# A change to a kernel

A Trainium2 kernel in raw Bass. Each change is traced through the code before it is run; then its result is given, and at the end why.

## The inputs

From the reference program:

~~~python
kernel_name = 'mk_adaln_ffn_d2_seqx_r4_2b4a86'
~~~

The reference program's inputs, by name, type and shape:

~~~text
x: float32 [2, 1024, 256]
fside_16xSxS_0: float32 [16, 1024, 1024]
cond_64: float32 [2, 64]
mask_BxS_bk0: bool [2, 1024]
L0_cond_g_in: float32 [256]
L0_cond_null_attn_bias: float32 [16]
L0_cond_Wq: float32 [256, 1024]
L0_cond_Wkv: float32 [256, 128]
L0_cond_Wo: float32 [1024, 256]
L0_cond_g_out: float32 [256]
L0_ffn_norm_weight: float32 [256]
L0_ffn_router_weight: float32 [16, 256]
L0_ffn_router_bias: float32 [16]
L0_ffn_fc1_weight: float32 [16, 1024, 256]
L0_ffn_fc1_bias: float32 [16, 1024]
L0_ffn_fc2_weight: float32 [16, 256, 1024]
L0_ffn_fc2_bias: float32 [16, 256]
L1_cond_wt: float32 [8, 256]
L1_cond_wg: float32 [8, 64]
L1_cond_w_gate: float32 [8, 256, 128]
L1_cond_w_up: float32 [8, 256, 128]
L1_cond_w_down: float32 [8, 128, 256]
L1_cond_sw_gate: float32 [256, 256]
L1_cond_sw_up: float32 [256, 256]
L1_cond_sw_down: float32 [256, 256]
L1_ffn_w_router: float32 [256, 8]
L1_ffn_w1: float32 [8, 256, 1024]
L1_ffn_b1: float32 [8, 1024]
L1_ffn_w2: float32 [8, 1024, 256]
L1_ffn_b2: float32 [8, 256]
~~~

## The kernel

This version passes the check below. Parts that the changes do not touch are left out, as marked.

~~~python
from contextlib import ExitStack
import concourse.bass as bass
from concourse import mybir
P = 128
F32 = mybir.dt.float32
I32 = mybir.dt.int32
U32 = mybir.dt.uint32
U8 = mybir.dt.uint8
F32R = mybir.dt.float32r
HIGH = -4096
ALU = mybir.AluOpType
ACT = mybir.ActivationFunctionType
AX = mybir.AxisListType.X
ds = bass.ds
B, N, D = 2, 1024, 256
KD = D // P
T = B * N // P
QT = N // P
H, DH = 16, 64
E0, F0 = 16, 1024
FC = F0 // P
CAP = B * N // E0
E1, M1 = 8, 128
EG = E1 + 2
BLK = 2 * B * N // P + E1
ROW = D + E0
RING = 4
SUB = 96
NSUB = 3
WIDE = SUB * NSUB
WBLK = 2 * B * N // WIDE + E1
# ... lines 32 to 36 left out
CW = B * N // CPE
# ... lines 38 to 42 left out
def done(n):
    return n + 1
def moe_kernel(nc, x, bias, cond, condT, mask, g_in, null_bias, wq, wkv, wo, g_out, norm_w, rw, rb,
               w1, b1, w2, b2, wt, wg, wgate, wup, wdown, wr, v1, c1, v2, c2, out, upto="end"):
    with ExitStack() as ctx:
        def sem(name):
            return ctx.enter_context(nc.semaphore(name))
        def sb(name, shape, dt=F32, into=ctx):
            return into.enter_context(nc.sbuf_tensor(name, shape, dt))
        def ps(name, shape, into):
            return into.enter_context(nc.psum_tensor(name, shape, F32))
# ... lines 54 to 62 left out
        w1_sb = sb("w1_sb", [P, RING, KD, F0])
        w2_sb = sb("w2_sb", [P, RING, FC, D])
# ... lines 65 to 176 left out
        def live_tiles(eng, name, on_tile, on_keys=None, after=None):
# ... lines 178 to 180 left out
            with eng.Fori(0, B) as b:
                first = eng.value_load(start[0:1, ds(b, 1)], min_val=0, max_val=QT)
# ... lines 183 to 222 left out
                    def link(ins):
                        steps[0] += 1
                        ins.then_inc(moments, 1)
                        dve.wait_ge(moments, steps[0])
# ... lines 227 to 292 left out
        with ExitStack() as ph:
# ... lines 294 to 330 left out
            with nc.Block() as block:
# ... lines 332 to 348 left out
                def _(pool):
                    def keys(b, qt, kt, nq, nk):
# ... lines 351 to 358 left out
                        for g in range(4):
                            part = by_bank(bias_sb[:, ds(nk % 2, 1)].rearrange("p a h k -> p (a h) k"), g)
                            pool.tensor_tensor(part, part, repeat(comb[:], 4), ALU.add).then_inc(bias_ready, 1)
# ... lines 362 to 433 left out
                def _(act):
                    last = act.alloc_register("act_last")
# ... lines 436 to 440 left out
                    def columns(n):
                        act.wait_ge(row_turned, n + 1)
                        act.activation(col[:].rearrange("p k t -> p (k t)"), pT[:, 0, 0:D], ACT.Copy).then_inc(col_ready, 1)
# ... lines 444 to 457 left out
                    def keys(b, qt, kt, nq, nk):
# ... lines 459 to 463 left out
                        def keep(g):
                            act.wait_ge(t_done, nk * 4 + g + 1)
                            if g >= 2:
                                act.wait_ge(pv_done, done(nk * 4 + g - 1))
                            act.activation(PT[:, g % 2].rearrange("p h q -> p (h q)"), pT[:, g % 2], ACT.Copy).then_inc(pt_ready, 1)
# ... lines 469 to 474 left out
                    def after(b, qt, nq, nk):
                        act.wait_ge(ot_done, nq * 2 + 4)
                        act.activation(OT[:, FC // 2:FC].rearrange("p c q -> p (c q)"), pT[:, 1], ACT.Copy).then_inc(ot_high, 1)
# ... lines 478 to 485 left out
                def _(dve):
                    def moments_of(at, rows):
# ... lines 488 to 490 left out
                        dve.tensor_tensor(mv[:, 2:3], st6[:, 1:2], st6[:, 4:5], ALU.subtract).then_inc(f_step, 1)
# ... lines 492 to 497 left out
                    last = dve.alloc_register("dve_last")
# ... lines 499 to 502 left out
                    def norms(n, heads_done, keep):
# ... lines 504 to 512 left out
                        dve.tensor_scalar(yr[:], yr[:], mv[:, 0:1], mv[:, 7:8], ALU.subtract, ALU.mult).then_inc(f_step, 1)
# ... lines 514 to 538 left out
                    def keep():
                        tile = dve.snap(last)
                        dve.tensor_scalar(lg_all[:, ds(tile, 1)].rearrange("p a e -> p (a e)"), lgr[:], 1.0, None,
                                          ALU.mult).then_inc(lt_kept, 1)
                        dve.tensor_scalar(LT_all[:, ds(tile * P, P)], pT[0:E0, 0, 0:P], 1.0, None,
                                          ALU.mult).then_inc(q_done, 1)
# ... lines 545 to 550 left out
                    def keys(b, qt, kt, nq, nk):
# ... lines 552 to 597 left out
                        for half in range(2):
                            dve.wait_ge(pv_done, done(nk * 4 + 2 * half + 2))
                            mine = O[:, 8 * half:8 * half + 8].rearrange("p h d -> p (h d)")
                            dve.tensor_tensor(mine, mine, pO[:, half], ALU.add).then_inc(k_done, 1)
# ... lines 602 to 614 left out
        with ExitStack() as picked:
            b1_sb = sb("b1_sb", [P, E0, FC], into=picked)
            b2_sb = sb("b2_sb", [P, E0, D], into=picked)
            with ExitStack() as ph:
                top = sb("top", [P, 2, T], into=ph)
                chunk = sb("chunk", [P, 2, CW], into=ph)
# ... lines 621 to 642 left out
                soft, soft_exp, gates_out, step, e_in, chunk_in, lists_in, pe_step, c_step = [
                    sem(n) for n in ("soft", "soft_exp", "gates_out", "pick_step", "e_in", "chunk_in", "lists_in",
# ... lines 645 to 647 left out
                with nc.Block() as block:
                    @block.sync
                    def _(sp):
                        sp.dma_start(chunk[:, 0], LT[:].rearrange("e (c k) -> e c k", c=CPE)).then_inc(chunk_in, 16)
# ... lines 652 to 681 left out
                    def _(dve):
                        dve.tensor_reduce(top[:, 0], lg[:], AX, ALU.max).then_inc(soft, 1)
                        dve.wait_ge(soft, 1)
                        dve.tensor_tensor(lg[:], lg[:], bcast(top[:, 0], E0), ALU.subtract).then_inc(soft, 1)
# ... lines 686 to 695 left out
                        def link(ins):
                            put(ins)
                            dve.wait_ge(step, steps[0])
# ... lines 699 to 791 left out
            def expert_phase(tag, src, width, dst, out_width, gidx, sidx, gates, from_row, b1t, b2t, w1t, w2t,
                             experts, act_fn, counts):
                with ExitStack() as ph:
# ... lines 795 to 801 left out
                    pY = ps(tag + "pY", [P, 512], ph)
                    names = ("gathered", "turned", "xt_ready", "fc1_done", "gelu_done", "fc2_done", "y_read", "yg_ready",
                             "scattered", "gi_set", "si_set", "spare_set")
                    (gathered, turned, xt_ready, fc1_done, gelu_done, fc2_done, y_read, yg_ready, scattered, gi_set,
                     si_set, spare_set) = [sem(f"{tag}_{n}") for n in names]
                    def per_block(eng, name, body, begin=None):
                        if counts is None:
                            with eng.Fori(0, experts // RING) as r:
                                for u in range(RING):
                                    if begin:
                                        begin(r, RING * r + u, u)
                                    body(RING * r + u, RING * r + u, u)
                            return
                        nblk, _ = counts
                        reg = eng.alloc_register(f"{tag}_{name}")
                        eng.reg_mov(reg, 0)
                        with eng.Fori(0, experts // RING) as r:
                            for u in range(RING):
                                e = RING * r + u
                                if begin:
                                    begin(r, e, u)
                                n = eng.value_load(nblk[0:1, ds(e, 1)], min_val=0, max_val=B * N // P)
                                with eng.If(n > 0):
                                    with eng.Fori(0, n):
                                        body(eng.snap(reg), e, u)
                                        eng.reg_add(reg, reg, 1)
                    with nc.Block() as block:
                        @block.sync
                        def _(sp):
                            for s in (fc2_done, y_read, yg_ready):
                                sp.sem_inc(s, 1)
                            with sp.Fori(0, experts // RING - 1) as r:
                                for u in range(RING):
                                    if counts is None:
                                        sp.wait_ge(fc2_done, done(RING * r + u + 1))
                                    else:
                                        end = sp.value_load(counts[1][0:1, ds(RING * r + u, 1)], min_val=0, max_val=BLK)
                                        sp.wait_ge(fc2_done, done(end))
                                    load_expert_at(sp, w1t, w2t, RING * r + u + RING, u)
                        @block.gpsimd
                        def _(pool):
                            def gather(j, n):
                                pool.tensor_copy(gi[:], gidx[:, ds(j, 1)] if not isinstance(j, int) else gidx[:, j:j + 1]).then_inc(gi_set, 1)
# ... lines 845 to 854 left out
                            def body(j, e, u):
                                pool.wait_ge(turned, j + 2)
                                pool.wait_ge(xt_ready, j + 2)
                                pool.wait_ge(gathered, j * 16 + 32)
                                held_here(pool, 1)
                                gather(j + 2, 2)
                                pool.wait_ge(scattered, j * 16 + 16)
                                held_here(pool, 2)
                                pool.tensor_copy(si[:], sidx[:, ds(j, 1)]).then_inc(si_set, 1)
                                pool.wait_ge(yg_ready, done(j + 1))
                                pool.wait_ge(si_set, j + 1)
                                held_here(pool, 3)
                                pool.indirect_dma_start(dst, bass.IndirectOffsetOnAxis(ap=si[:], axis=0), yg[:], None,
                                                        compute_op=ALU.add).then_inc(scattered, 16)
                            per_block(pool, "pool", body)
                        @block.tensor
                        def _(pe):
# ... lines 872 to 877 left out
                            def begin(r, e, u):
                                pe.wait_ge(w_in[u], r * 32 + (w_round[0] + 1) * 32)
                            def body(j, e, u):
                                pe.wait_ge(xt_ready, j + 1)
                                for c in range(FC):
                                    for k in range(KD):
                                        ins = pe.matmul(pH[:, c // 4, (c % 4) * P:(c % 4 + 1) * P], w1_sb[:, u, k, c * P:(c + 1) * P],
                                                        XT[:, k], start=(k == 0), stop=(k == KD - 1))
                                    if c % 4 == 3:
                                        ins.then_inc(fc1_done, 1)
                                turn(j + 1)
                                pe.wait_ge(y_read, done(j))
                                for c in range(FC):
# ... lines 891 to 897 stand in the diff
                                act.wait_ge(fc2_done, done(j))
                                for c in range(FC):
                                    if c % 4 == 0:
                                        act.wait_ge(fc1_done, j * 2 + c // 4 + 1)
                                    act.activation(hT[:, c], pH[:, c // 4, (c % 4) * P:(c % 4 + 1) * P], act_fn,
                                                   bias=b1t[:, ds(e, 1), c]).then_inc(gelu_done, 1)
                            per_block(act, "act", body)
                        @block.vector
                        def _(dve):
# ... lines 907 to 916 left out
                            def body(j, e, u):
                                dve.wait_ge(fc1_done, j * 2 + 2)
                                column(j + 1)
                                dve.wait_ge(fc2_done, done(j + 1))
                                dve.wait_ge(yg_ready, done(j))
                                dve.tensor_tensor(yt[:], pY[:, 0:D], b2t[:, ds(e, 1)].rearrange("p a d -> p (a d)"), ALU.add).then_inc(y_read, 1)
                                dve.wait_ge(y_read, done(j + 1))
                                dve.wait_ge(scattered, j * 16 + 16)
                                gate = gates[:, ds(j, 1)]
                                if out_width > D:
                                    dve.tensor_scalar(yg[:, D:D + 1], gate, 1.0, None, ALU.mult)
                                dve.tensor_scalar(yg[:, 0:D], yt[:], gate, None, ALU.mult).then_inc(yg_ready, 1)
# ... lines 929 to 945 left out
        c2_sb = sb("c2_sb", [P, E1, KD], into=late)
        zpad = sb("zpad", [P, D], into=late)
        dense = ctx.enter_context(ExitStack())
        xc = sb("xc", [P, T, D], into=dense)
        late_const = sem("late_const")
        c_late = sem("c_late")
        acc1_set = sem("acc1_set")
        x_high, x_split, x_kept = sem("x_high"), sem("x_split"), sem("x_kept")
# ... lines 954 to 969 left out
        x1T = sb("x1T", [P, KD, B * N], into=dense)
        xparts = sb("xparts", [P, 2, KD, B * N], F32R, into=dense)
        NCH, CH = 4, 512
        STEPS = EG * NCH
# ... lines 974 to 988 stand in the diff
                self.lT = shared.lT if shared else sb(tag + "lT", [E1, 2, CH], into=ph)
                self.pt = shared.pt if shared else ps(tag + "pt", [P, 2, KD, 512], ph)
                self.pl, self.pb = banks[:, 0:2], banks[:, 2]
                self.row_ready, self.turned, self.low_ready, self.high_ready, self.lg_done, self.lt_ready, self.back = [
                    sem(tag + n) for n in ("row_ready", "turned", "low_ready", "high_ready", "lg_done", "lt_ready", "back")]
# ... lines 994 to 1029 left out
            def scalar(self, act, between=None):
                def keep(c):
                    act.wait_ge(self.lg_done, c + 1)
                    if c >= 2:
                        act.wait_ge(self.back, c - 1)
                    bias = 0.0 if self.cond_bias is None else self.cond_bias[:, c * CH // N:c * CH // N + 1]
                    act.activation(self.lT[:, c % 2], self.pl[0:E1, c % 2], ACT.Identity, bias=bias).then_inc(self.lt_ready, 1)
                for c in range(NCH):
                    act.wait_ge(self.turned, 2 * c + 1)
                    act.activation(x1T[:, 0, c * CH:(c + 1) * CH], self.pt[:, c % 2, 0], ACT.Copy).then_inc(self.low_ready, 1)
# ... lines 1040 to 1044 left out
            def vector_half(self, dve, c):
                dve.wait_ge(self.turned, 2 * c + 2)
                dve.tensor_copy(x1T[:, 1, c * CH:(c + 1) * CH], self.pt[:, c % 2, 1]).then_inc(self.high_ready, 1)
        with ExitStack() as ph:
            sums = sb("sums", [P, T, D + 1], into=ph)
# ... lines 1050 to 1059 left out
            y_out = sem("y_out")
            pc = low_banks[:, 3]
# ... lines 1062 to 1083 stand in the diff
            def gated_sync(sp):
                for u in range(RING):
# ... lines 1086 to 1149 stand in the diff
                dve.memset(xc[:], 0.0).then_inc(acc_done, 1)
                def hidden(s, at):
# ... lines 1152 to 1167 stand in the diff
                        ins = dve.scalar_tensor_tensor(xc[:, t], pY[:, c % 2, j // 2, (j % 2) * D:(j % 2 + 1) * D],
                                                       W[:, t, ds(e, 1)], xc[:, t], ALU.mult, ALU.add)
                    ins.then_inc(acc_done, 1)
                all_steps(dve, body)
# ... lines 1172 to 1179 stand in the diff
                    sp.dma_start(wr_sb[:], wr).then_inc(f_in, 16)
                    for c in range(NCH):
                        sp.dma_start(sums[:, TC * c:TC * c + TC],
                                     acc0[CH * c:CH * (c + 1), :].rearrange("(t p) d -> p t d", p=P)).then_inc(sums_in[c], 16)
                    sp.dma_start(c1_sb[:], c1).then_inc(c_late, 16)
                    sp.dma_start(c2_sb[:], c2).then_inc(c_late, 16)
# ... lines 1186 to 1195 left out
                    sp.wait_ge(acc_done, done(STEPS + 1))
# ... lines 1197 to 1199 left out
                def _(pool):
# ... lines 1201 to 1203 left out
                    pool.memset(W[:, :, E1:EG], 1.0).then_inc(late_const, 1)
                    for c in range(NCH):
                        at = slice(CH * c, CH * c + CH)
                        pool.wait_ge(x_high, c + 1)
                        pool.tensor_tensor(xparts[:, 1, :, at], x1T[:, :, at], xhigh[:, :, at], ALU.subtract).then_inc(x_split, 1)
                    gated_pool(pool)
                @block.vector
                def _(dve):
                    steps = [0]
                    def link(ins):
                        steps[0] += 1
                        ins.then_inc(f_step, 1)
                        dve.wait_ge(f_step, steps[0])
                    def columns(c):
# ... lines 1218 to 1221 left out
                        upper_bits(dve, xhigh[:, :, at], x1T[:, :, at]).then_inc(x_high, 1)
                    for c in range(NCH):
                        ts = slice(TC * c, TC * c + TC)
                        dve.wait_ge(sums_in[c], 16)
                        link(dve.tensor_scalar(den[:, 0, ts], sums[:, ts, D], 0.0, None, ALU.is_le))
                        link(dve.tensor_tensor(den[:, 0, ts], den[:, 0, ts], sums[:, ts, D], ALU.add))
                        link(dve.reciprocal(den[:, 1, ts], den[:, 0, ts]))
                        for t in range(TC * c, TC * c + TC):
                            dve.scalar_tensor_tensor(x_sb[:, t], sums[:, t, 0:D], den[:, 1, t:t + 1], x_sb[:, t],
                                                     ALU.mult, ALU.add).then_inc(route.row_ready, 1)
# ... lines 1232 to 1239 stand in the diff
                    dve.wait_ge(late_const, 3)
                    top_two(dve, link)
# ... lines 1242 to 1252 left out
                    dve.wait_ge(second.back, NCH)
                    link(dve.tensor_copy(lg[:].rearrange("p t e -> p (t e)"), second.pb[:, 0:T * E1]))
                @block.scalar
                def _(act):
                    act.wait_ge(cond_done, 1)
                    act.activation(cond_bias[:], pc[0:E1, 0:B], ACT.Copy).then_inc(cond_kept, 1)
                    act.wait_ge(cond_kept, 1)
                    def keep_high(c):
# ... lines 1261 to 1271 stand in the diff
                    second.scalar(act)
                @block.tensor
                def _(pe):
                    pe.wait_ge(f_in, 64)
                    pe.matmul(pc[0:E1, 0:B], wg_sb[:], cT[:], start=True, stop=True).then_inc(cond_done, 1)
                    route.tensor(pe, lambda c: pe.wait_ge(route.row_ready, TC * c + TC), lambda: None, lambda: None)
                    gated_tensor(pe)
                    def sums_are(s):
                        pe.wait_ge(acc_done, done(s + 2))
# ... lines 1281 to 1286 left out
        w1l = sb("w1l", [P, 2, KD, F0], F32R, into=late)
        w2h = sb("w2h", [P, 2, FC, D], F32R, into=late)
        w2l = sb("w2l", [P, 2, FC, D], F32R, into=late)
        w_hi, w_lo = sem("w_hi"), sem("w_lo")
        W_ROUND = E0 // RING
        def keep_high(act, e):
            act.wait_ge(w_in[e % RING], 32 * (W_ROUND + 1 + e // RING))
            act.activation(w1h[:, e % 2].rearrange("p k f -> p (k f)"),
# ... lines 1295 to 1307 stand in the diff
        gidx = sb("gidx", [SUB, COLS], U32, into=late)
        sidx = sb("sidx", [SUB, COLS], U32, into=late)
        nblk = sb("nblk", [1, E1], I32, into=late)
        with ExitStack() as ph:
            before = sb("before", [P, P], into=ph)
# ... lines 1313 to 1318 left out
            blocks = sb("blocks", [P, 4, E1], into=ph)
            at = sb("at", [P, 2, T], into=ph)
# ... lines 1321 to 1329 left out
            (h_const, h_step, h_exp, counted, a_ready, a_used) = [sem(f"h_{n}") for n in (
                "const", "step", "exp", "counted", "a_ready", "a_used")]
            m_ready = sem("h_m_ready")
            b_ready = sem("h_b_ready")
            g_ready = sem("h_g_ready")
            with nc.Block() as block:
                @block.gpsimd
                def _(pool):
# ... lines 1338 to 1340 left out
                              allow_small_or_imprecise_dtypes=True).then_inc(h_const, 1)
                    pool.iota(spare[:], pattern=[[0, COLS // NSUB], [SUB, NSUB]], base=B * N, channel_multiplier=1,
# ... lines 1343 to 1348 stand in the diff
                        for n in range(2):
                            pool.wait_ge(b_ready, 2 * c + n + 1)
# ... lines 1351 to 1353 left out
                def _(dve):
                    steps = [0]
                    def link(ins):
                        steps[0] += 1
                        ins.then_inc(h_step, 1)
                        dve.wait_ge(h_step, steps[0])
# ... lines 1360 to 1365 left out
                    for n in range(4):
                        a, b, w = n % 2, (n + 1) % 2, 1 << n
                        link(dve.tensor_copy(tot[:, b, 0:w], tot[:, a, 0:w]))
# ... lines 1369 to 1374 stand in the diff
                        link(dve.tensor_copy(blocks[:, b, 0:w], blocks[:, a, 0:w]))
                        link(dve.tensor_tensor(blocks[:, b, w:E1], blocks[:, a, w:E1], blocks[:, a, 0:E1 - w], ALU.add))
                    link(dve.tensor_copy(nblk[:], blocks[0:1, 3]))
                    link(dve.tensor_tensor(blocks[:, 3], blocks[:, 0], blocks[:, 3], ALU.subtract))
                    link(dve.tensor_scalar(blocks[:, 3], blocks[:, 3], float(WIDE), float(WIDE), ALU.mult, ALU.add))
                    link(dve.tensor_copy(slot[:, 0], blocks[:, 3]))
# ... lines 1381 to 1388 left out
                    link(dve.tensor_scalar(block_of[:], block_of[:], ROUND, ROUND, ALU.add, ALU.subtract))
                    link(dve.scalar_tensor_tensor(lanes[:], block_of[:], -float(SUB), at[:], ALU.mult, ALU.add))
                    cols = lane[:, 0:COLS]
                    for c in range(NCH):
                        ts = slice(TC * c, TC * c + TC)
                        for n in range(2):
# ... lines 1395 to 1400 stand in the diff
                    link(dve.tensor_scalar(empty[:], pM[0:SUB, 0:COLS], 0.0, None, ALU.is_equal))
                    link(dve.tensor_tensor(empty[:], empty[:], spare[:], ALU.mult))
# ... lines 1403 to 1416 left out
                def _(pe):
# ... lines 1418 to 1421 left out
                    for t in range(T):
                        if t % TC == 0:
                            pe.wait_ge(a_ready, 2 * (t // TC) + 2)
                            pe.wait_ge(g_ready, 2 * (t // TC) + 2)
# ... lines 1426 to 1431 left out
        with ExitStack() as ph:
# ... lines 1433 to 1438 left out
            yT = sb("nyT", [P, KD, WIDE], into=ph)
# ... lines 1440 to 1444 left out
            pY = ps("npY", [P, 2, 512], ph)
            (gathered, turned, xh_ready, x_ready, fc1_done, gelu_done, hh_ready, h_ready, fc2_done, y_biased, y_turned,
             yg_ready, scattered, gi_set, si_set, y_zero) = [sem(f"n_{n}") for n in (
                 "gathered", "turned", "xh_ready", "x_ready", "fc1_done", "gelu_done", "hh_ready", "h_ready", "fc2_done",
                 "y_biased", "y_turned", "yg_ready", "scattered", "gi_set", "si_set", "y_zero")]
            def per_block(eng, name, body, begin=None):
# ... lines 1451 to 1462 stand in the diff
                @block.sync
                def _(sp):
                    sp.sem_inc(gelu_done, FC)
                    for s in (fc2_done, y_biased):
                        sp.sem_inc(s, 1)
                    for e in range(E1 - RING):
                        sp.wait_ge(w_lo, 2 * e + 2)
                        load_expert(sp, v1, v2, e + RING, e)
                @block.gpsimd
                def _(pool):
# ... lines 1473 to 1490 left out
                    pool.dma_start(held[:, 1:2], ones[:, 0:1]).then_inc(scattered, 16)
                    pool.wait_ge(scattered, 16)
# ... lines 1493 to 1499 stand in the diff
                        held_here(pool, 1)
                        gather(j + 2)
                    scatter(per_block(pool, "pool", body))
                @block.tensor
                def _(pe):
# ... lines 1505 to 1511 left out
                    def turn_back(j):
                        pe.wait_ge(y_biased, j + 1)
                        for s in range(NSUB):
                            for k in range(KD):
                                ins = pe.transpose(pX[0:SUB, s // 2, (s % 2) * D + k * P:(s % 2) * D + (k + 1) * P],
                                                   yT[:, k, s * SUB:(s + 1) * SUB], ident[:])
# ... lines 1518 to 1528 stand in the diff
                                turn_back(j)
                            pe.wait_ge(gelu_done, j * FC + c + 5)
                            for k in range(KD):
                                at = slice(c * P, (c + 1) * P)
                                pe.matmul(pH[:, c % 4, 0:WIDE], w1l[:, u, k, at], xh[:, k], start=(k == 0), stop=False)
                                pe.matmul(pH[:, c % 4, 0:WIDE], w1h[:, u, k, at], xl[:, k], start=False, stop=False)
# ... lines 1535 to 1538 left out
                        for c in range(FC):
                            if c % 2 == 0:
                                pe.wait_ge(h_ready, j * (FC // 2) + c // 2 + 1)
                            for k in range(KD):
                                at = slice(k * P, (k + 1) * P)
                                pe.matmul(pY[:, k, 0:WIDE], w2l[:, u, c, at], hh[:, c], start=(c == 0), stop=False)
# ... lines 1545 to 1551 stand in the diff
                def _(act):
                    def columns(j):
# ... lines 1554 to 1573 stand in the diff
                        dve.wait_ge(xh_ready, j + 1)
                        dve.tensor_tensor(xl[:], pX[:, :, 0:WIDE], xh[:], ALU.subtract).then_inc(x_ready, 1)
                    def gated(j):
                        dve.wait_ge(y_turned, j + 1)
                        dve.wait_ge(scattered, j * (16 * NSUB) + 16)
                        for s in range(NSUB):
                            ins = dve.tensor_scalar(yg[:, s], pX[0:SUB, s // 2, (s % 2) * D:(s % 2 + 1) * D],
# ... lines 1581 to 1594 stand in the diff
                            two = slice(2 * p, 2 * p + 2)
                            dve.wait_ge(gelu_done, j * FC + 2 * p + 2 + FC)
                            dve.tensor_copy(hh[:, two], h[:, two]).then_inc(hh_ready, 1)
# ... lines 1598 to 1604 stand in the diff
            @block.sync
            def _(sp):
# ... lines 1607 to 1643 left out
~~~

## The check

Each version is built for the chip and then run in the instruction-level simulator with its race detector on. The run must end, and the outputs must be finite and agree with the reference within bounds. A version can fail by a data race, a semaphore race, a deadlock, NaN or inf, wrong values, a read of memory that it has not written, or a refusal by the build. The simulator fills memory that was never written with NaN and refuses most reads of bytes that still belong to an earlier tile.

## Change 1, to the kernel above

~~~diff
--- before.py
+++ after.py
@@ -891,7 +891,7 @@
                                     pe.wait_ge(gelu_done, j * FC + c + 1)
                                     ins = pe.matmul(pY[:, 0:D], hT[:, c], w2_sb[:, u, c], start=(c == 0), stop=(c == FC - 1))
                                 ins.then_inc(fc2_done, 1)
-                            per_block(pe, "pe", body, begin)
+                            per_block(pe, "pe", body)
                         @block.scalar
                         def _(act):
                             def body(j, e, u):
@@ -974,15 +974,16 @@
         TC = CH // P
         def upper_bits(eng, part, whole):
             return eng.tensor_scalar(part.bitcast(I32), whole.bitcast(I32), HIGH, None, ALU.bitwise_and)
-        gw = sb("gw", [P, 2, KD, M1], into=dense)
-        uw = sb("uw", [P, 2, KD, M1], into=dense)
-        dw = sb("dw", [P, 2, D], into=dense)
+        GW = 2 * KD * M1 + D
+        cw = sb("cw", [P, 2, GW], into=dense)
         cw_in = [sem(f"cw_in{u}") for u in range(2)]
         def load_gated(eng, e, u):
             one = ds(e, 1)
-            eng.dma_start(gw[:, u], wgate[one].rearrange("a (k p) m -> p (a k) m", p=P)).then_inc(cw_in[u], 16)
-            eng.dma_start(uw[:, u], wup[one].rearrange("a (k p) m -> p (a k) m", p=P)).then_inc(cw_in[u], 16)
-            eng.dma_start(dw[:, u], wdown[one].rearrange("a p d -> p (a d)")).then_inc(cw_in[u], 16)
+            eng.dma_start(cw[:, u, 0:KD * M1].rearrange("p (k m) -> p k m", k=KD),
+                          wgate[one].rearrange("a (k p) m -> p (a k) m", p=P)).then_inc(cw_in[u], 16)
+            eng.dma_start(cw[:, u, KD * M1:2 * KD * M1].rearrange("p (k m) -> p k m", k=KD),
+                          wup[one].rearrange("a (k p) m -> p (a k) m", p=P)).then_inc(cw_in[u], 16)
+            eng.dma_start(cw[:, u, 2 * KD * M1:GW], wdown[one].rearrange("a p d -> p (a d)")).then_inc(cw_in[u], 16)
         class Logits:
             def __init__(self, tag, ph, rows, router, banks, cond_bias=None, shared=None):
                 self.rows, self.router, self.cond_bias = rows, router, cond_bias
@@ -1062,22 +1063,24 @@
             sums_in = [sem(f"f_sums_in{c}") for c in range(NCH)]
             f_in, f_step, cond_done, cond_kept, f_exp = [
                 sem(f"f_{n}") for n in ("in", "step", "cond_done", "cond_kept", "exp")]
-            high = sb("high", [P, 2, 2, KD, M1], into=ph)
-            gparts = sb("gparts", [P, 2, 2, KD, M1], F32R, into=ph)
-            uparts = sb("uparts", [P, 2, 2, KD, M1], F32R, into=ph)
-            ga = sb("ga", [P, CH], into=ph)
-            lk = sb("lk", [P, CH], into=ph)
-            hid = sb("hid", [P, 2, CH], into=ph)
+            cparts = sb("cparts", [P, 2, 2, GW], F32R, into=ph)
+            spent = sums[:].rearrange("p t d -> p (t d)")
+            half = TC * (D + 1)
+            hid = spent[:, 0:2 * CH].rearrange("p (u n) -> p u n", u=2)
+            ga = spent[:, half:half + CH]
+            lk = spent[:, half + CH:half + 2 * CH]
+            hidh = sb("hidh", [P, 2, CH], F32R, into=ph)
+            hidl = sb("hidl", [P, 2, CH], F32R, into=ph)
             pG, pU = route.pt[:, :, 0], route.pt[:, :, 1]
             pY = low_banks[:].rearrange("p (a b) n -> p a b n", a=2)
-            w_high, w_split, w_kept, up_done, ga_ready, lk_ready, hid_ready, down_done, acc_done = [
-                sem(f"d_{n}") for n in ("w_high", "w_split", "w_kept", "up_done", "ga_ready", "lk_ready",
-                                        "hid_ready", "down_done", "acc_done")]
+            w_kept, w_split, up_done, ga_ready, lk_ready, hid_ready, hi_ready, lo_ready, down_done, acc_done = [
+                sem(f"d_{n}") for n in ("w_kept", "w_split", "up_done", "ga_ready", "lk_ready",
+                                        "hid_ready", "hi_ready", "lo_ready", "down_done", "acc_done")]
             def all_steps(eng, body):
                 def pair(r, peeled):
                     for u in range(2):
                         for c in range(NCH):
-                            body(2 * r + u, (2 * r + u) * NCH + c, u, c, peeled and u == 1 and c == NCH - 1)
+                            body(2 * r + u, (2 * r + u) * NCH + c, u, c, peeled and u == 1)
                 with eng.Fori(0, EG // 2 - 1) as r:
                     pair(r, False)
                 pair(EG // 2 - 1, True)
@@ -1086,64 +1089,68 @@
                     load_expert(sp, v1, v2, u, u)
                 with sp.Fori(0, EG // 2 - 1) as r:
                     for u in range(2):
-                        sp.wait_ge(down_done, (2 * r + u + 1) * NCH)
+                        sp.wait_ge(w_split, 2 * r + u + 1)
                         load_gated(sp, 2 * r + u + 2, u)
                 sp.wait_ge(acc1_set, 32)
+            def rest_of_weights(pool, e, u):
+                pool.wait_ge(w_kept, e + 1)
+                pool.tensor_tensor(cparts[:, u, 1], cw[:, u], cparts[:, u, 0], ALU.subtract).then_inc(w_split, 1)
             def gated_pool(pool):
-                with pool.Fori(0, EG // 2) as r:
-                    for u in range(2):
-                        pool.wait_ge(w_high, 2 * (2 * r + u) + 2)
-                        for n, (part, whole) in enumerate(((gparts, gw), (uparts, uw))):
-                            pool.tensor_tensor(part[:, u, 1], whole[:, u], high[:, u, n], ALU.subtract).then_inc(w_split, 1)
+                def body(e, s, u, c, last):
+                    if c == 1 and not last:
+                        rest_of_weights(pool, e + 1, 1 - u)
+                    pool.wait_ge(hi_ready, s + 1)
+                    pool.wait_ge(down_done, done(s))
+                    pool.tensor_tensor(hidl[:, c % 2], hid[:, c % 2], hidh[:, c % 2], ALU.subtract).then_inc(lo_ready, 1)
+                rest_of_weights(pool, 0, 0)
+                all_steps(pool, body)
             def gated_tensor(pe):
-                def up(s, u, c, at):
+                def up(u, c):
                     chunk = slice(c * CH, (c + 1) * CH)
-                    for parts, pp in ((gparts, pG), (uparts, pU)):
+                    for n, pp in enumerate((pG, pU)):
                         for k in range(KD):
+                            at = slice((n * KD + k) * M1, (n * KD + k + 1) * M1)
                             for wn, xn in ((0, 1), (1, 0), (0, 0)):
-                                ins = pe.matmul(pp[:, at], parts[:, u, wn, k], xparts[:, xn, k, chunk],
+                                ins = pe.matmul(pp[:, c % 2], cparts[:, u, wn, at], xparts[:, xn, k, chunk],
                                                 start=(k == 0 and (wn, xn) == (0, 1)), stop=(k == KD - 1 and (wn, xn) == (0, 0)))
                     ins.then_inc(up_done, 1)
-                pe.wait_ge(x_split, 1)
-                pe.wait_ge(x_kept, 1)
-                pe.wait_ge(w_split, 2)
-                pe.wait_ge(w_kept, 2)
-                pe.wait_ge(cw_in[0], 48)
-                up(0, 0, 0, 0)
+                pe.wait_ge(w_kept, 1)
+                pe.wait_ge(w_split, 1)
+                for c in range(2):
+                    pe.wait_ge(x_split, c + 1)
+                    pe.wait_ge(x_kept, c + 1)
+                    up(0, c)
+                pe.wait_ge(x_split, NCH)
+                pe.wait_ge(x_kept, NCH)
                 def body(e, s, u, c, last):
-                    if not last:
-                        if c == NCH - 1:
-                            nxt = 1 - u
-                            rounds = (s - (u * NCH + c)) * 6
-                            pe.wait_ge(cw_in[nxt], rounds + (48 if u == 0 else 96))
-                            pe.wait_ge(w_split, 2 * e + 4)
-                            pe.wait_ge(w_kept, 2 * e + 4)
-                        pe.wait_ge(x_split, NCH)
-                        pe.wait_ge(x_kept, NCH)
-                        pe.wait_ge(hid_ready, done(s))
-                        up(s + 1, u if c < NCH - 1 else 1 - u, (c + 1) % NCH, (c + 1) % 2)
-                    pe.wait_ge(hid_ready, done(s + 1))
+                    if not (last and c >= NCH - 2):
+                        if c == NCH - 2:
+                            pe.wait_ge(w_split, e + 2)
+                        pe.wait_ge(hid_ready, s + 1)
+                        up(u if c < NCH - 2 else 1 - u, (c + 2) % NCH)
+                    pe.wait_ge(lo_ready, s + 1)
                     pe.wait_ge(acc_done, done(s))
                     for j in range(4):
-                        ins = pe.matmul(pY[:, c % 2, j // 2, (j % 2) * D:(j % 2 + 1) * D], hid[:, c % 2, j * P:(j + 1) * P],
-                                        dw[:, u], start=True, stop=True)
+                        for hn, wn in ((hidl, 0), (hidh, 1), (hidh, 0)):
+                            ins = pe.matmul(pY[:, c % 2, j // 2, (j % 2) * D:(j % 2 + 1) * D], hn[:, c % 2, j * P:(j + 1) * P],
+                                            cparts[:, u, wn, 2 * KD * M1:GW], start=(hn is hidl), stop=(hn is hidh and wn == 0))
                     ins.then_inc(down_done, 1)
                 all_steps(pe, body)
-            def gated_keep(act, u):
-                for n, part in enumerate((gparts, uparts)):
-                    act.activation(part[:, u, 0], high[:, u, n], ACT.Copy).then_inc(w_kept, 1)
             def gated_scalar(act):
+                def keep(u, e, arrived):
+                    act.wait_ge(cw_in[u], arrived)
+                    act.activation(cparts[:, u, 0], cw[:, u], ACT.Copy).then_inc(w_kept, 1)
                 def body(e, s, u, c, last):
-                    if c == 2 and not (isinstance(e, int) and e == EG - 1):
-                        act.wait_ge(w_high, 2 * e + 4)
-                        gated_keep(act, 1 - u)
                     act.wait_ge(up_done, s + 1)
-                    act.wait_ge(hid_ready, done(s))
+                    act.wait_ge(lk_ready, s)
                     act.activation(ga[:], pG[:, c % 2], ACT.Copy).then_inc(ga_ready, 1)
+                    if c == 1 and not last:
+                        act.wait_ge(down_done, done(s))
+                        keep(1 - u, e + 1, (s - (u * NCH + c)) * 6 + (48 if u == 0 else 96))
+                    act.wait_ge(hid_ready, s + 1)
+                    act.wait_ge(down_done, done(s))
+                    act.activation(hidh[:, c % 2], hid[:, c % 2], ACT.Copy).then_inc(hi_ready, 1)
                 all_steps(act, body)
-            def split_weights(dve, u):
-                for n, whole in enumerate((gw, uw)):
-                    upper_bits(dve, high[:, u, n], whole[:, u]).then_inc(w_high, 1)
             def gated_vector(dve):
                 dve.wait_ge(x_kept, NCH)
                 dve.wait_ge(x_split, NCH)
@@ -1152,16 +1159,15 @@
                     dve.wait_ge(ga_ready, s + 1)
                     dve.scalar_tensor_tensor(lk[:], ga[:], 0.01, ga[:], ALU.mult, ALU.max).then_inc(lk_ready, 1)
                     dve.wait_ge(lk_ready, s + 1)
+                    if not isinstance(s, int) or s >= 2:
+                        dve.wait_ge(lo_ready, s - 1)
                     dve.tensor_tensor(hid[:, at], lk[:], pU[:, at], ALU.mult).then_inc(hid_ready, 1)
                 hidden(0, 0)
+                hidden(1, 1)
                 def body(e, s, u, c, last):
-                    if c == 1 and not (isinstance(e, int) and e == EG - 1):
-                        dve.wait_ge(cw_in[1 - u], (s - (u * NCH + c)) * 6 + (48 if u == 0 else 96))
-                        split_weights(dve, 1 - u)
-                    if not last:
-                        dve.wait_ge(hid_ready, done(s + 1))
-                        hidden(s + 1, (c + 1) % 2)
-                    dve.wait_ge(down_done, s + 1)
+                    if not (last and c >= NCH - 2):
+                        hidden(s + 2, c % 2)
+                    dve.wait_ge(down_done, s + 3)
                     dve.wait_ge(acc_done, done(s + 1))
                     for j in range(4):
                         t = 4 * c + j
@@ -1172,8 +1178,8 @@
             with nc.Block() as block:
                 @block.sync
                 def _(sp):
-                    for s in (hid_ready, acc_done):
-                        sp.sem_inc(s, 1)
+                    sp.sem_inc(acc_done, 1)
+                    sp.sem_inc(down_done, 2)
                     sp.dma_start(wt_sb[:], wt).then_inc(f_in, 16)
                     sp.dma_start(wg_sb[:], wg).then_inc(f_in, 16)
                     sp.dma_start(cT[:], condT).then_inc(f_in, 16)
@@ -1232,8 +1238,6 @@
                         if c >= 1:
                             columns(c - 1)
                     columns(NCH - 1)
-                    dve.wait_ge(cw_in[0], 48)
-                    split_weights(dve, 0)
                     dve.wait_ge(route.back, NCH)
                     link(dve.tensor_copy(lg[:].rearrange("p t e -> p (t e)"), route.pb[:, 0:T * E1]))
                     softmax(dve, link, lambda: dve.wait_ge(f_exp, 1))
@@ -1261,11 +1265,11 @@
                         at = slice(CH * c, CH * c + CH)
                         act.wait_ge(x_high, c + 1)
                         act.activation(xparts[:, 0, :, at], xhigh[:, :, at], ACT.Copy).then_inc(x_kept, 1)
+                    act.wait_ge(cw_in[0], 48)
+                    act.activation(cparts[:, 0, 0], cw[:, 0], ACT.Copy).then_inc(w_kept, 1)
                     route.scalar(act, lambda c: keep_high(c - 2) if c >= 2 else None)
                     act.wait_ge(f_step, 3 * NCH + 3)
                     act.activation(lg[:], lg[:], ACT.Exp, scale=0.5).then_inc(f_exp, 1)
-                    act.wait_ge(w_high, 2)
-                    gated_keep(act, 0)
                     keep_high(2)
                     keep_high(3)
                     gated_scalar(act)
@@ -1295,13 +1299,13 @@
                            w1_sb[:, e % RING].rearrange("p k f -> p (k f)"), ACT.Copy).then_inc(w_hi, 1)
             act.activation(w2h[:, e % 2].rearrange("p c d -> p (c d)"),
                            w2_sb[:, e % RING].rearrange("p c d -> p (c d)"), ACT.Copy).then_inc(w_hi, 1)
-        def low_first(dve, e):
-            dve.wait_ge(w_hi, 2 * e + 1)
-            dve.tensor_tensor(w1l[:, e % 2].rearrange("p k f -> p (k f)"), w1_sb[:, e % RING].rearrange("p k f -> p (k f)"),
+        def low_first(eng, e, n):
+            eng.wait_ge(w_hi, 2 * n + 1)
+            eng.tensor_tensor(w1l[:, e % 2].rearrange("p k f -> p (k f)"), w1_sb[:, e % RING].rearrange("p k f -> p (k f)"),
                               w1h[:, e % 2].rearrange("p k f -> p (k f)"), ALU.subtract).then_inc(w_lo, 1)
-        def low_second(dve, e):
-            dve.wait_ge(w_hi, 2 * e + 2)
-            dve.tensor_tensor(w2l[:, e % 2].rearrange("p c d -> p (c d)"), w2_sb[:, e % RING].rearrange("p c d -> p (c d)"),
+        def low_second(eng, e, n):
+            eng.wait_ge(w_hi, 2 * n + 2)
+            eng.tensor_tensor(w2l[:, e % 2].rearrange("p c d -> p (c d)"), w2_sb[:, e % RING].rearrange("p c d -> p (c d)"),
                               w2h[:, e % 2].rearrange("p c d -> p (c d)"), ALU.subtract).then_inc(w_lo, 1)
         COLS = WCOLS
         gtab = sb("gates2", [SUB, COLS], into=late)
@@ -1343,6 +1347,7 @@
                               allow_small_or_imprecise_dtypes=True).then_inc(h_const, 1)
                     pool.affine_select(out=before[:], in_=ones[:], compare_op=ALU.is_ge, fill=0.0, base=-1,
                                        pattern=[[1, P]], channel_multiplier=-1).then_inc(h_const, 1)
+                    low_first(pool, 0, 0)
                     pool.wait_ge(h_const, 4)
                     for c in range(NCH):
                         ts = slice(TC * c, TC * c + TC)
@@ -1369,6 +1374,7 @@
                         link(dve.tensor_tensor(tot[:, b, w:T], tot[:, a, w:T], tot[:, a, 0:T - w], ALU.add))
                     link(dve.tensor_scalar(blocks[:, 0], tot[:, 0, T - 1], 1.0 / WIDE, 0.5 - 0.5 / WIDE, ALU.mult, ALU.add))
                     link(dve.tensor_scalar(blocks[:, 0], blocks[:, 0], ROUND, ROUND, ALU.add, ALU.subtract))
+                    link(dve.tensor_scalar(blocks[:, 0], blocks[:, 0], 1.0, None, ALU.max))
                     link(dve.tensor_copy(blocks[:, 3], blocks[:, 0]))
                     for n in range(3):
                         a, b, w = (0, 1, 2)[n], (1, 2, 0)[n], 1 << n
@@ -1395,6 +1401,7 @@
                             dve.tensor_tensor(A[:, ts, n], repeat(lane[:, 0:SUB], TC), bcast(lanes[:, n, ts], SUB), ALU.is_equal)
                             dve.tensor_tensor(Bv[:, ts, n, 2], repeat(cols, TC), bcast(block_of[:, n, ts], COLS),
                                               ALU.is_equal).then_inc(b_ready, 1)
+                    low_second(dve, 0, 0)
                     dve.wait_ge(a_used, 1)
                     link(dve.tensor_scalar(tok1[:], pM[0:SUB, 0:COLS], 1.0, 0.0, ALU.subtract, ALU.max))
                     dve.tensor_copy(gidx[:], tok1[:])
@@ -1451,12 +1458,12 @@
                 reg = eng.alloc_register(f"n_{name}")
                 eng.reg_mov(reg, 0)
                 for e in range(E1):
-                    if begin:
-                        begin(eng.snap(reg), e)
-                    n = eng.value_load(nblk[0:1, e:e + 1], min_val=0, max_val=WBLK)
-                    with eng.If(n > 0):
-                        with eng.Fori(0, n):
-                            body(eng.snap(reg), e)
+                    n = eng.value_load(nblk[0:1, e:e + 1], min_val=1, max_val=WBLK)
+                    body(eng.snap(reg), e, True)
+                    eng.reg_add(reg, reg, 1)
+                    with eng.If(n > 1):
+                        with eng.Fori(1, n):
+                            body(eng.snap(reg), e, False)
                             eng.reg_add(reg, reg, 1)
                 return eng.snap(reg)
             with nc.Block() as block:
@@ -1493,7 +1500,7 @@
                     pool.wait_ge(turned, 1)
                     pool.wait_ge(gathered, 16 * NSUB)
                     gather(1)
-                    def body(j, e):
+                    def body(j, e, first):
                         scatter(j)
                         pool.wait_ge(turned, j + 2)
                         pool.wait_ge(gathered, j * (16 * NSUB) + 32 * NSUB)
@@ -1518,11 +1525,10 @@
                         ins.then_inc(y_turned, 1)
                     pe.wait_ge(y_zero, 1)
                     turn(0)
-                    def begin(j, e):
-                        pe.wait_ge(w_hi, 2 * e + 2)
-                        pe.wait_ge(w_lo, 2 * e + 2)
-                    def body(j, e):
+                    def body(j, e, first):
                         u = e % 2
+                        if first:
+                            pe.wait_ge(w_lo, 2 * e + 2)
                         pe.wait_ge(x_ready, j + 1)
                         for c in range(FC):
                             if c == FC // 2:
@@ -1545,7 +1551,7 @@
                                 pe.matmul(pY[:, k, 0:WIDE], w2h[:, u, c, at], hl[:, c], start=False, stop=False)
                                 ins = pe.matmul(pY[:, k, 0:WIDE], w2h[:, u, c, at], hh[:, c], start=False, stop=(c == FC - 1))
                         ins.then_inc(fc2_done, 1)
-                    total = per_block(pe, "pe", body, begin)
+                    total = per_block(pe, "pe", body)
                     pe.wait_ge(x_ready, total + 1)
                     turn_back(total)
                 @block.scalar
@@ -1554,20 +1560,16 @@
                         act.wait_ge(turned, j + 1)
                         act.activation(xh[:], pX[:, :, 0:WIDE], ACT.Copy).then_inc(xh_ready, 1)
                     columns(0)
-                    def begin(j, e):
-                        if e + 1 < E1:
-                            act.wait_ge(fc2_done, j + 1)
-                            keep_high(act, e + 1)
-                    def body(j, e):
+                    def body(j, e, first):
                         for c in range(FC):
                             act.wait_ge(fc1_done, j * FC + c + 1)
                             act.activation(h[:, c], pH[:, c % 4, 0:WIDE], ACT.Gelu_apprx_tanh,
                                            bias=c1_sb[:, e, c:c + 1]).then_inc(gelu_done, 1)
                         columns(j + 1)
-                        act.wait_ge(fc2_done, j + 2)
-                        act.activation(yT[:, 0], pY[:, 0, 0:WIDE], ACT.Identity, bias=c2_sb[:, e, 0:1])
-                        act.activation(yT[:, 1], pY[:, 1, 0:WIDE], ACT.Identity, bias=c2_sb[:, e, 1:2]).then_inc(y_biased, 1)
-                    per_block(act, "act", body, begin)
+                        if first and e + 1 < E1:
+                            act.wait_ge(fc2_done, j + 1)
+                            keep_high(act, e + 1)
+                    per_block(act, "act", body)
                 @block.vector
                 def _(dve):
                     def columns(j):
@@ -1581,14 +1583,8 @@
                                                     gtab[:, ds(j * NSUB + s, 1)], None, ALU.mult)
                         ins.then_inc(yg_ready, 1)
                     dve.memset(yT[:], 0.0).then_inc(y_zero, 1)
-                    low_first(dve, 0)
                     columns(0)
-                    low_second(dve, 0)
-                    def begin(j, e):
-                        if e + 1 < E1:
-                            low_first(dve, e + 1)
-                            low_second(dve, e + 1)
-                    def body(j, e):
+                    def body(j, e, first):
                         for p in range(FC // 2):
                             if p == FC // 4:
                                 gated(j)
@@ -1598,7 +1594,14 @@
                             dve.wait_ge(hh_ready, j * (FC // 2) + p + 1)
                             dve.tensor_tensor(hl[:, two], h[:, two], hh[:, two], ALU.subtract).then_inc(h_ready, 1)
                         columns(j + 1)
-                    gated(per_block(dve, "dve", body, begin))
+                        if first and e + 1 < E1:
+                            low_first(dve, e + 1, e + 1)
+                            low_second(dve, e + 1, e + 1)
+                        dve.wait_ge(fc2_done, j + 2)
+                        for k in range(KD):
+                            ins = dve.tensor_scalar(yT[:, k], pY[:, k, 0:WIDE], c2_sb[:, e, k:k + 1], None, ALU.add)
+                        ins.then_inc(y_biased, 1)
+                    gated(per_block(dve, "dve", body))
         late.close()
         result_out = sem("result_out")
         with nc.Block() as block:
~~~

### Trace

1. Hunks in order.
 - expert_phase, PE block: `per_block(pe, "pe", body, begin)` loses `begin`. It touches `w_in[u]`, `w1_sb` and `w2_sb`.
 - `gw`, `uw` and `dw` become `cw`; `load_gated` issues three DMAs onto `cw_in[u]`.
 - `cparts`, `hidh` and `hidl` are new; `hid`, `ga` and `lk` become views of `sums`; the semaphore set changes.
 - Gated sync, pool, tensor, scalar and vector bodies are rewritten with two steps of lookahead.
 - The initial increments are now `acc_done` 1 and `down_done` 2.
 - The early split moves to ScalarE after `cw_in[0]` 48.
 - `low_first` and `low_second` take an engine; expert 0's calls move to the list phase.
 - `blocks[:, 0]` gets a maximum with 1; `per_block` peels each expert's first block.
 - The second MoE phase drops its `begin` functions, and the `yT` bias moves to VectorE.

2. First hunk. The removed call ran `pe.wait_ge(w_in[u], r * 32 + (w_round[0] + 1) * 32)` before each expert. `begin` is still defined, but `per_block` defaults it to None, and `if begin:` now skips it in both branches. What else puts the weight DMA before the matmul? The waits printed in the PE body are on `xt_ready`, `y_read` and `gelu_done`, none on `w_in`.

3. Hand run for experts = 16, the `counts is None` branch, RING = 4. At r=0, u=0, PE reads `w1_sb[:, 0]` after `xt_ready` 1. At r=1, u=0, the expert is 4. SP waited `fc2_done >= done(1) = 2`, which is the seed plus expert 0, and then `load_expert_at` rewrote slot 0. PE meanwhile runs experts 1, 2 and 3 and then reads `w1_sb[:, 0, k, ...]` for expert 4 with `xt_ready >= 5`. At the last trip, r=3, u=3, PE reads slot 3 for expert 15, loaded after `fc2_done >= done(12) = 13`.

4. Could the order come round through another engine? `xt_ready` belongs to the gathered token transpose. Pool's `gathered` counts the gather DMA. `gelu_done` comes from ScalarE, whose body waits on `fc2_done` and `fc1_done` only. `y_read` comes from VectorE, whose printed waits are on `fc1_done`, `fc2_done`, `yg_ready`, `y_read` and `scattered`. No printed body in this block waits on `w_in`. SP waits on `fc2_done` before issuing, which orders earlier reads before the new write, not the write before the next read. "DMA: Bandwidth & Descriptors" in the Trainium skill states that data has landed only when the full completion count has arrived. So the weight DMA write and the matmul read of `w1_sb` and `w2_sb` are unordered.

5. Could the left-out lines 872 to 877 close it? They precede the bodies and run at most once per phase; a wait there cannot cover loads SP issues at r=0, 1 and 2 inside the loop. The body is printed in full. The race stands from expert 4 at the latest.

6. Is this instead a read of unwritten bytes? Slots 0 to 3 were filled for experts 0 to 3 by earlier loads, whose lines are not shown; from round 1 the slot holds the older expert's initialised weights. The access is a race, which may or may not also give wrong numbers.

7. Space in the gated phase. GW = 2*2*128 + 256 = 768. `cw` is 2*768*4 = 6144 bytes, equal to `gw` 2048 + `uw` 2048 + `dw` 2048. `cparts` is 12288, equal to `high`, `gparts` and `uparts` at 4096 each. `hidh` and `hidl` add 8192, while `ga`, `lk` and `hid` removed 8192. Growth is zero.

8. Views of `sums`: half = 4*257 = 1028; `hid` spans 0 to 1023, `ga` 1028 to 1539, `lk` 1540 to 2051 of 4112. Does ScalarE write `ga` before the last read of `sums`? `ga` follows `up_done`, which follows the route work and thus every `row_ready`. Ordered.

9. Gated counts. `down_done` starts at 2, so step s brings it to s+3, which VectorE waits for. Pool and ScalarE wait `done(s)` = s+1, meaning steps to s-2 finished, the last readers of `hidl` and `hidh` slot c%2. `keep` at c=1, s=4e+1 covers step 4e-1, the last reader of the other `cparts` slot. `cw_in`: for e=0 it waits 48 on slot 1, for e=1 it waits 96 on slot 0; a middle trip e=4, s=17 gives 16*6+48 = 144, the third load of slot 1. The last pair is peeled and skips only u=1. These agree.

10. `hid` reuse: `hidden(s + 2)` waits `lo_ready >= s + 1`, so Pool's read of step s is complete, and Pool had waited on ScalarE's `hi_ready`. `up` for s+2 waits `hid_ready >= s + 1`, after both `pG` and `pU` slots were read. Nothing breaks. SP refills `cw[:, u]` after `w_split`, which follows `w_kept`.

11. Second MoE. `blocks` at least 1 matches `min_val=1`. PE waits only `w_lo >= 2e+2`, but each low part waited on `w_hi`. ScalarE's `keep_high(e + 1)` waits `fc2_done >= j + 1`, which with the seed 1 covers the preceding expert's last block. VectorE writes `yT` after `fc2_done` j+2; PE ran `turn_back(j)` earlier in that body, and `turn_back(j + 1)` waits `y_biased` before `pY` is rewritten. Pool and VectorE both raise `w_lo` for expert 0, and the wait is for the sum of 2. The operands are legal: VectorE reads one PSUM tensor and writes SBUF.

12. Weighing. The later hunks trace clean where printed. The first expert phase comes earlier in the program, and its PE weight reads have no wait on the weight DMAs on any schedule, so the detector should meet that first. Wrong values or a NaN could follow from it but rank lower. The forecast is a data race between the `w1_sb`/`w2_sb` load and the expert matmuls.

Verdict before the run: it fails with a data race (chance of passing: 3 in 100).

### Result

The version failed with a data race.

~~~text
RaceCondition: Single-core race (core 0)
READ(w1_sb) without proper synchronization with prior op WRITE(w1_sb) that updates w_in0 to 48, but this READ only waited on w_in0 >= 32. The prior op is SDMA packets on HWDGE queue of SP (qSPDynamicHW) engines 0,1,2,3,4,5,6,7,8,9,10,11,12,13,14,15 (#34 on engine 0).
Prior Instruction I-2001 :  SP DMACopy out=[dt.float32@w1_sb_set:[[8192, 128], [1024, 2], [1, 1024]], R64[SP_bcreg0_lo:SP_bcreg0_hi]] in=[dt.float32@in_w1_set:R[SP_tmp_1999][[1024, 128], [131072, 2], [1, 1024]], R64[SP_bcreg0_lo:SP_bcreg0_hi]] queue=qSPDynamicHW mode=Copy oob_is_err=True cce_op=AluOpType.bypass single_packet=False ant_dge_precooked=True  update:S[w_in0]+=16
Current Instruction I-2213 :  PE Matmult wait:S[m_xt_ready]>=R[PE_tmp_2210] out=[dt.float32@mpH_set:[[1024, 128], [1, 128]]] in=[dt.float32@mXT_set:[[256, 128], [1, 128]], dt.float32@w1_sb_set:[[8192, 128], [1, 128]]] start_tensor_calc=True stop_tensor_calc=False tile_size=(128, 128) tile_position=(0, 0) 
~~~

## Trying a fix

Steps 2 to 5 found this fault. I-2001 is the `w1_sb` load that takes `w_in0` to 48; matmul I-2213 waits on `m_xt_ready`, with `w_in0` covered only to 32. The `per_block` call must pass `begin` again, waiting for both loads.

~~~diff
--- before.py
+++ after.py
@@ -892,5 +892,5 @@
                                     ins = pe.matmul(pY[:, 0:D], hT[:, c], w2_sb[:, u, c], start=(c == 0), stop=(c == FC - 1))
                                 ins.then_inc(fc2_done, 1)
-                            per_block(pe, "pe", body)
+                            per_block(pe, "pe", body, begin)
                         @block.scalar
                         def _(act):
~~~

With `begin` passed, PE waits on `w_in[u]` for both DMAs of an expert before its first matmul, in every round, as in the version that passed. No count or space changes. The risk is a second fault in the gated phase or the second MoE phase, which the run had not reached; their printed counts trace clean. The second MoE phase needs no `begin`, since `w_lo` carries the order of `w_hi`. A pass is likely. Chance of passing: 90 in 100.

The patched version passed the check.

The pass bears out the cause, and the forecast held; the patched version was not run on a chip. The patch cures the fault with the wait that the kernel had before, and adds no order beyond it. It gives up one line of the change, and with it PE's freedom to start an expert before its weights land. The later hunks pass together, but none was tested alone. The printed lines show no further place to mend.

## Why change 1 failed

The deciding rule is the one the trace takes from the skill page: a DMA's data has landed only when its full completion increment has arrived. Before the change, `begin` made PE wait for that count ahead of every expert. SP's wait on `fc2_done` protects only the old weights from being overwritten early. A chip could multiply by old or partly replaced weights; how often is not run.

The trace in hindsight. The verdict was right. Steps 2 to 4 decided it and hold.

Step 5 is false in "run at most once per phase". `turn` is called as `turn(j + 1)` in every PE body and has no printed definition, so the left-out lines likely hold code that runs on each trip. The step rested on those lines; the message settles its doubt.

Step 12 is false in "have no wait on the weight DMAs on any schedule": the message credits PE with the count of the first load, so that load was covered and the refill was not.

The counts in steps 7 to 11 hold on recount. The patched version keeps all those later hunks and passes, so the race hid no second fault that this check finds.

To carry over. When a change drops an optional callback such as `begin`, list the waits inside it. For each ring slot refilled by DMA, check that the consumer is still ordered after the refill has landed, usually by a wait for its full count, either its own or on a semaphore raised after another engine's wait for that count, since the producer's wait before reloading orders only the opposite direction.
